# A change to a kernel

A Trainium2 kernel in raw Bass. Each change is traced through the code before it is run; then its result is given, and at the end why.

## The inputs

From the reference program:

~~~python
kernel_name = 'mk_xattn_ffn_d1_seqx_r8_8507f4'
~~~

The reference program's inputs, by name, type and shape:

~~~text
x: float32 [128, 64, 128]
ctx_1024: float32 [128, 64, 128]
L0_xattn_ig_kernel: float32 [384, 4]
L0_xattn_ig_bias: float32 [4]
L0_xattn_fg_kernel: float32 [384, 4]
L0_xattn_fg_bias: float32 [4]
L0_xattn_outnorm_weight: float32 [4, 32]
L0_ffn_ln_gamma: float32 [128]
L0_ffn_ln_beta: float32 [128]
L0_ffn_abel_w: float32 [128, 128]
L0_ffn_abel_b: float32 [128]
L0_ffn_moe_gate_w: float32 [128, 8]
L0_ffn_moe_gate_b: float32 [8]
L0_ffn_ew1: float32 [8, 128, 256]
L0_ffn_eb1: float32 [8, 256]
L0_ffn_ew2: float32 [8, 256, 128]
L0_ffn_eb2: float32 [8, 128]
L0_ffn_gens: float32 [3, 128, 128]
L0_ffn_gc_w: float32 [256, 1]
L0_ffn_gc_b: float32 [1]
~~~

## The kernel

This version passes the check below. Parts that the changes do not touch are left out, as marked.

~~~python
from contextlib import ExitStack
import concourse.bass as bass
from concourse import mybir
F32 = mybir.dt.float32
F32R = mybir.dt.float32r
BF16 = mybir.dt.bfloat16
ALU = mybir.AluOpType
ACT = mybir.ActivationFunctionType
AX_X = mybir.AxisListType.X
P = 128
S = 64
D = 128
NH = 4
DH = D // NH
SEQ = 8
C = 4
T = C * P
E = 8
HID = 256
HF = HID // P
WT_COL = 512 - P
EL_ROWS = 2 * NH + 4
V1 = DH + 1
EPS_NORM = 1e-5
EPS_HEAD = 1e-6
EPS_DEN = 1e-6
QK_SCALE = DH ** -0.5
NEG = -1e30
HALVINGS = 7
DEGREE = 8
NROT = 3
VECTOR_QUERY, VECTOR_ATTEND, VECTOR_NORM, VECTOR_ROUTE, VECTOR_MIX = 4, 5, 14, 14, 1
POOL_ATTEND, POOL_NORM, POOL_MIX = 1, 1, 1
POOL_EYES, POOL_XBD, POOL_STEPS = 3, 4, 16
JOBS, BIAS_JOB = 9, 5
def job_of(e):
    return e + (e > 4)
def job_bank(par, job):
    return 2 + (JOBS * par + job) % 2
class Links:
    def __init__(self, eng, sem, per_tile, tile):
        self.eng, self.sem, self.per_tile, self.base, self.n = eng, sem, per_tile, tile * per_tile, 0
    def __call__(self, ins):
        self.n += 1
        ins.then_inc(self.sem, 1)
        self.eng.wait_ge(self.sem, self.base + self.n)
    def end(self):
        assert self.n == self.per_tile, (self.n, self.per_tile)
def after(eng, sem, value):
    if not isinstance(value, int) or value > 0:
        eng.wait_ge(sem, value)
def build(nc, x, ctx_in, ig_w, ig_b, fg_w, fg_b, onorm_w, ln_g, ln_b, abel_w, abel_b, mg_w, mg_b,
          ew1, eb1, ew2, eb2, gens, gc_w, gc_b, out):
    TILES = x.shape[0] // SEQ
# ... lines 55 to 57 left out
    with ExitStack() as stack:
        def sb(name, shape, dt=F32):
            return stack.enter_context(nc.sbuf_tensor(name, shape, dt))
        def sem(name):
            return stack.enter_context(nc.semaphore(name))
        pa = stack.enter_context(nc.psum_tensor("pa", [P, 4, 512], F32))
        pb = stack.enter_context(nc.psum_tensor("pb", [P, 4, 512], F32))
# ... lines 65 to 76 left out
        w2r = sb("w2r", [P, E * HF, D])
# ... lines 78 to 80 left out
        b2t = sb("b2t", [P, C, E])
        b2m = sb("b2m", [32, C])
        b2b = sb("b2b", [32, C, D])
        b2p = sb("b2p", [96, C, D], F32R)
# ... lines 85 to 102 left out
        rot = sb("rot", [P, 2, D])
# ... lines 104 to 119 left out
        gt = sb("gt", [P, 2 * NH, C])
        gT = sb("gT", [32, P])
# ... lines 122 to 199 left out
        s_setup_v = sem("s_setup_v")
        s_ready_v = sem("s_ready_v")
        s_gat_ps = sem("s_gat_ps")
        s_exp_ps = sem("s_exp_ps")
        s_exp_t = sem("s_exp_t")
        s_exp_u = sem("s_exp_u")
        s_rot_ps = sem("s_rot_ps")
        s_rot = sem("s_rot")
        s_w2_ps = sem("s_w2_ps")
        s_w2t = sem("s_w2t")
        s_w2r = sem("s_w2r")
        s_b1_ps = sem("s_b1_ps")
        s_b1 = sem("s_b1")
        s_b2b = sem("s_b2b")
        s_x = [sem("s_x0"), sem("s_x1")]
        s_c = [sem("s_c0"), sem("s_c1")]
        s_v_query = sem("s_v_query")
        s_v_attend = sem("s_v_attend")
        s_v_route = sem("s_v_route")
        s_v_norm = sem("s_v_norm")
        s_v_mix = sem("s_v_mix")
        s_g_attend = sem("s_g_attend")
        s_g_norm = sem("s_g_norm")
        s_g_mix = sem("s_g_mix")
# ... lines 224 to 234 left out
        s_gT_ps = sem("s_gT_ps")
        s_gT = sem("s_gT")
# ... lines 237 to 250 left out
        s_hm = sem("s_hm")
# ... lines 252 to 287 left out
        EXP_STEPS = DEGREE - 1 + HALVINGS
        N_EARLY = 16 * 12
        block = stack.enter_context(nc.Block())
        @block.sync
        def _(sp):
# ... lines 293 to 304 left out
            def gate_rows(u):
                sp.wait_ge(s_gT, u + 1)
                for j in range(2):
                    sp.dma_start(gr[:, j, :], gT[16 * j:16 * j + 16, :].rearrange("r (b t) -> r b t", b=2)
                                 ).then_inc(s_gr, 16)
            def decay_rows(u):
                sp.wait_ge(s_gs, u + 1)
                sp.dma_start(el[0:2 * NH].bitcast(F32), gs[:, :].bitcast(F32)).then_inc(s_erow, 16)
                for b in range(2):
                    sp.dma_start(er[2 * NH + b:EL_ROWS:2].bitcast(F32), ms[b::2, :].bitcast(F32)
                                 ).then_inc(s_erow, 16)
# ... lines 316 to 320 left out
            def bcast(row, n):
                return row.rearrange("(a n) -> a n", a=1).broadcast_to([P, n])
# ... lines 323 to 346 left out
            gate_rows(1)
            def body(t, par, stored=True):
                load(t + 2, par)
                decay_rows(t + 1)
                if stored:
                    store(t - 2, par)
                gate_rows(t + 2)
# ... lines 354 to 364 left out
        def _(pool):
# ... lines 366 to 409 left out
            def carry():
                g.tensor_tensor(carrier[:, :], mhalf[0:1, 0:1], mhalf[0:1, 0:1], ALU.mult)
            def query_rstd(u):
                pool.wait_ge(s_xvar, u + 1)
                g.tensor_tensor(rstd[:, :], var[:, :], mhalf[:, 0:C], ALU.pow).then_inc(s_xrstd, 1)
# ... lines 415 to 424 left out
            def head_rstd(u):
                pool.wait_ge(s_hvar, u + 1)
                g.tensor_tensor(hrs[:, :], hvar[:, :], mhalf[:, :], ALU.pow).then_inc(s_hrs, 1)
# ... lines 428 to 446 left out
            def gate_abel(t, par):
                after(pool, s_zz, t)
                pool.wait_ge(s_ab, t + 1)
                g.tensor_tensor(z1[:, :, :], ab[:, par], gc1[:, :].unsqueeze(1).broadcast_to([P, C, D]), ALU.mult)
# ... lines 451 to 455 left out
            def mix_terms(t, par):
                g.tensor_tensor(diff[:, :, :], acc[:, par], ab[:, par], ALU.subtract)
                g.tensor_tensor(bab2[:, :, :], base[:, par], ab[:, par], ALU.add).then_inc(s_db, 1)
            def body(t, par, attend=True, norm=True, experts=True, mix=True):
                other = 1 - par
                link_a = Links(pool, s_g_attend, POOL_ATTEND, t + 2)
                link_n = Links(pool, s_g_norm, POOL_NORM, t + 1)
                link_m = Links(pool, s_g_mix, POOL_MIX, t - 1)
                if attend:
                    query_rstd(t + 2)
                if mix:
                    gate_sum(t - 1, other, link_m)
                if norm:
                    head_rstd(t + 1)
                    residual(t + 1, other, link_n)
                if attend:
                    values_split(t + 2, par, link_a)
                if norm:
                    norm_rstd(t + 1)
                if mix:
                    mix_terms(t - 1, other)
                if norm:
                    base_sum(t + 1, other)
                if experts:
                    gate_abel(t, par)
                for stage, link in ((attend, link_a), (norm, link_n), (mix, link_m)):
                    if stage:
                        link.end()
# ... lines 484 to 507 left out
        def _(act):
            a = nc.scalar
            def gelu(t, e):
                for f in range(HF):
                    act.wait_ge(s_h_ps, 16 * t + 2 * e + f + 1)
                    if e >= 2:
                        act.wait_ge(s_y_ps, JOBS * t + job_of(e - 2) + 1)
                    else:
                        after(act, s_y_ps, JOBS * (t - 1) + job_of(e + 6) + 1)
                    a.activation(hT[:, e % 2, f, :], pb[:, f, :], ACT.Gelu, bias=b1[:, e, f:f + 1]).then_inc(s_h, 1)
            def gelu_abel(t, par):
                act.wait_ge(s_abp, t + 1)
                after(act, s_db, t - 1)
                a.activation(ab[:, par], abp[:, :, :], ACT.Gelu).then_inc(s_ab, 1)
            def query_t(u):
                act.wait_ge(s_xqT_ps, u + 1)
                after(act, s_g_ps, u)
                for q in range(2):
                    ins = a.activation(xqT[:, 256 * q:256 * q + 256].rearrange("d (g b s) -> d b g s", g=2, b=2),
                                       pa[:, 0, 256 * q:256 * q + 256].rearrange("d (b g s) -> d b g s", b=2, g=2),
                                       ACT.Copy)
                ins.then_inc(s_xqT, 1)
            def query_heads(u):
                act.wait_ge(s_xqT, u + 1)
                after(act, s_qk, 2 * u)
                for h in range(NH):
                    rows = slice(DH * h, DH * h + DH)
                    ins = a.activation(xbd[rows, :, h, :], pa[rows, 0, :].rearrange("d (b s) -> d b s", b=SEQ),
                                       ACT.Copy)
                ins.then_inc(s_xbd, 1)
            def head_squares(u):
                act.wait_ge(s_hc, u + 1)
                a.activation(hsq[:, :, :], hc[:, :, :], ACT.Square).then_inc(s_hsq, 1)
            def log_sigmoid(u):
                act.wait_ge(s_gr, 32 * u + 32)
                a.activation(fabs[:, :], gr[:, 1, :], ACT.Abs).then_inc(s_fabs, 1)
                act.wait_ge(s_fabs, u + 1)
                a.activation(fexp[:, :], fabs[:, :], ACT.Exp, scale=-1.0).then_inc(s_fexp, 1)
                act.wait_ge(s_fexp, u + 1)
                a.activation(fln[:, :], fexp[:, :], ACT.Ln, bias=1.0).then_inc(s_fln, 1)
            def decay(u):
                act.wait_ge(s_enm_ps, u + 1)
                a.activation(enm[:, :, :].rearrange("p q n -> p (q n)"), pa[:, 2, 0:16], ACT.Exp,
                             scale=-1.0).then_inc(s_enm, 1)
                for n, q in enumerate((1, 0)):
                    act.wait_ge(s_e, 2 * u + n + 1)
                    a.activation(dm[:, 2 * q:2 * q + 2, :].rearrange("p k n -> p (k n)"), pa[:, 2 + q, :],
                                 ACT.Exp).then_inc(s_d, 1)
            def norm_t(u, par):
                act.wait_ge(s_yT_ps, u + 1)
                a.activation(xn[:, par, :], pa[:, 0, :], ACT.Identity, bias=lnb[:, 0:1],
                             scale=lng[:, 0:1]).then_inc(s_xn, 1)
            def route(u):
                act.wait_ge(s_dl, u + 1)
                a.activation(th[:, :], dl[:, :], ACT.Tanh, scale=0.5).then_inc(s_th, 1)
            def mix_gate(t):
                act.wait_ge(s_zs, t + 1)
                a.activation(zt[:, :], zs[:, :], ACT.Tanh, bias=hgcb[:, 0:1], scale=0.5).then_inc(s_zt, 1)
            def exp_square(n):
                act.wait_ge(s_exp_ps, n + 1)
                a.activation(um[:, (n + 1) % 2, :, :].rearrange("p r n -> p (r n)"), pb[:, 1, 0:NROT * P],
                             ACT.Copy).then_inc(s_exp_u, 1)
            def body(t, par, attend=True, norm=True, mix=True, routed=True):
                gelu(t, 0)
                if attend:
                    query_t(t + 2)
                if routed:
                    route(t)
                gelu(t, 1)
                gelu(t, 2)
                if norm:
                    head_squares(t + 1)
                if attend:
                    query_heads(t + 2)
                gelu(t, 3)
                gelu(t, 4)
                if attend:
                    log_sigmoid(t + 2)
                gelu(t, 5)
                if mix:
                    mix_gate(t - 1)
                gelu_abel(t, par)
                gelu(t, 6)
                if attend:
                    decay(t + 2)
                gelu(t, 7)
                if norm:
                    norm_t(t + 1, 1 - par)
            def second_weights(bank, n, dest, done):
                act.wait_ge(s_w2_ps, n + 1)
                a.activation(dest[:, 4 * (n % 4):4 * (n % 4) + 4, :].rearrange("p r n -> p (r n)"), pb[:, bank, :],
                             ACT.Copy).then_inc(done, 1)
            query_t(0)
            act.wait_ge(s_pool, POOL_XBD)
            query_heads(0)
            log_sigmoid(0)
            second_weights(2, 0, w2t, s_w2t)
            second_weights(3, 1, w2t, s_w2t)
            decay(0)
            act.wait_ge(s_w1, 16)
            a.activation(w1h[:, :, :], w1f[:, :, :], ACT.Copy).then_inc(s_w1h, 1)
            query_t(1)
            head_squares(0)
            query_heads(1)
            exp_square(7)
            second_weights(2, 2, w2t, s_w2t)
            second_weights(3, 3, w2t, s_w2t)
            log_sigmoid(1)
            exp_square(8)
            exp_square(9)
            act.wait_ge(s_early, N_EARLY)
            norm_t(0, 0)
            exp_square(10)
            exp_square(11)
            decay(1)
            exp_square(12)
            route(0)
            exp_square(13)
            second_weights(2, 6, w2r, s_w2r)
            second_weights(3, 7, w2r, s_w2r)
            act.wait_ge(s_ready_v, 1)
            body(0, 0, mix=False, routed=False)
            body(1, 1)
            with act.Fori(1, TILES // 2 - 1) as i:
                body(2 * i, 0)
                body(2 * i + 1, 1)
            body(TILES - 2, 0, attend=False)
            body(TILES - 1, 1, attend=False, norm=False)
            mix_gate(TILES - 1)
        @block.vector
        def _(dve):
            v = nc.vector
            g3 = "p r n -> p (r n)"
            steps = 0
            def step(ins):
# ... lines 643 to 646 left out
            def exp_start():
                dve.wait_ge(s_gens, 16)
                dve.wait_ge(s_pool, POOL_EYES)
                dve.wait_ge(s_gat_ps, 1)
                v.tensor_scalar(gat[:, :, :].rearrange(g3), pb[:, 0, 0:NROT * P], 2.0 ** -HALVINGS, None, ALU.mult)
                step(v.tensor_scalar(ga[:, :, :], ga[:, :, :], 2.0 ** -HALVINGS, None, ALU.mult))
                v.scalar_tensor_tensor(out=tm[:, 0], in0=ga[:, :, :], scalar=1.0 / DEGREE, in1=eye3[:, :, :],
                                       op0=ALU.mult, op1=ALU.add).then_inc(s_exp_t, 1)
                v.scalar_tensor_tensor(out=um[:, 0], in0=gat[:, :, :], scalar=1.0 / DEGREE, in1=eye3[:, :, :],
                                       op0=ALU.mult, op1=ALU.add).then_inc(s_exp_u, 1)
            def exp_step(n):
                dve.wait_ge(s_exp_ps, n + 1)
                tn = tm[:, (n + 1) % 2, :, :].rearrange(g3)
                un = um[:, (n + 1) % 2, :, :].rearrange(g3)
                k = DEGREE - 1 - n
                if k > 0:
                    v.scalar_tensor_tensor(out=tn, in0=pb[:, 0, 0:NROT * P], scalar=1.0 / k,
                                           in1=eye3[:, :, :].rearrange(g3), op0=ALU.mult,
                                           op1=ALU.add).then_inc(s_exp_t, 1)
                    v.scalar_tensor_tensor(out=un, in0=pb[:, 1, 0:NROT * P], scalar=1.0 / k,
                                           in1=eye3[:, :, :].rearrange(g3), op0=ALU.mult,
                                           op1=ALU.add).then_inc(s_exp_u, 1)
                else:
                    v.tensor_copy(tn, pb[:, 0, 0:NROT * P]).then_inc(s_exp_t, 1)
            def exp_end():
                for n in range(2):
                    dve.wait_ge(s_rot_ps, n + 1)
                    v.tensor_copy(rot[:, n, :], pb[:, 2 + n, 0:D]).then_inc(s_rot, 1)
            def biases_transposed():
                dve.wait_ge(s_b1_ps, 1)
                v.tensor_copy(b1[:, :, :].rearrange("p e f -> p (e f)"), pb[:, 2, 0:E * HF])
                v.tensor_copy(b2t[:, :, :], pb[:, 2, E * HF:E * HF + E].unsqueeze(1).broadcast_to([P, C, E])
                              ).then_inc(s_b1, 1)
            def expert_weights_turned():
                for n in range(2):
                    dve.wait_ge(s_w2_ps, 4 + n + 1)
                    v.tensor_copy(w2r[:, 4 * n:4 * n + 4, :].rearrange(g3), pb[:, n, :])
                dve.wait_ge(s_b1_ps, 2)
                v.tensor_tensor(b2b[:, :, :], pa[0:32, 1, 0:D].unsqueeze(1).broadcast_to([32, C, D]),
                                b2m[:, :].unsqueeze(2).broadcast_to([32, C, D]), ALU.mult).then_inc(s_b2b, 1)
                dve.wait_ge(s_b2b, 1)
                v.tensor_copy(b2p[0:32, :, :], b2b[:, :, :]).then_inc(s_b2b, 1)
                v.tensor_copy(b2p[32:64, :, :], b2b[:, :, :])
                dve.wait_ge(s_b2b, 2)
                v.tensor_tensor(b2p[64:96, :, :], b2b[:, :, :], b2p[0:32, :, :].bitcast(F32), ALU.subtract
                                ).then_inc(s_ready_v, 1)
            def gate_weights():
                dve.wait_ge(s_gate_w, 64)
                v.tensor_copy(wgq[:, :].rearrange("d (j h) -> d j h", j=2), wgr[:, 0])
                v.tensor_tensor(wgc[:, :].rearrange("d (j h) -> d j h", j=2), wgr[:, 1], wgr[:, 2],
                                ALU.add).then_inc(s_gates_v, 1)
            def fixed_rows():
                dve.wait_ge(s_pool, POOL_STEPS)
                v.tensor_copy(el[:, :, :, :], elc[:, :, :, :])
                v.tensor_copy(er[:, :, :, :], erc[:, :, :, :])
# ... lines 702 to 713 left out
            def query_stats(u, par, link):
                dve.wait_ge(s_x[par], 8 * (u - par) + 16)
                statistics(xs[:, par], link)
                v.tensor_scalar(var[:, :], vr[:, :], EPS_NORM, None, ALU.add).then_inc(s_xvar, 1)
            def query_norm(u, par):
                dve.wait_ge(s_xrstd, u + 1)
                after(dve, s_xqT_ps, u)
                for c in range(C):
                    ins = v.tensor_scalar(xq[:, c, :], xs[:, par, c, :], mean[:, c:c + 1], rstd[:, c:c + 1],
                                          ALU.subtract, ALU.mult)
                ins.then_inc(s_xq, 1)
            def context_t(u):
                dve.wait_ge(s_cT_ps, u + 1)
                after(dve, s_qk, 2 * u)
                v.tensor_copy(cT[:, :], pa[:, 1, :]).then_inc(s_cT, 1)
            def gates_plus_bias(u):
                dve.wait_ge(s_g_ps, u + 1)
                v.tensor_tensor(gt[:, :, :], pa[:, 2, 0:32].rearrange("p (n k) -> p n k", k=C),
                                bg[:, :, :].rearrange("p j h -> p (j h)").unsqueeze(2).broadcast_to([P, 2 * NH, C]),
                                ALU.add).then_inc(s_gt, 1)
            def gates_out(u):
                dve.wait_ge(s_gT_ps, u + 1)
                v.tensor_copy(gT[:, :], pa[0:32, 2, P:2 * P]).then_inc(s_gT, 1)
            def decay_rows(u, link):
                dve.wait_ge(s_fln, u + 1)
                link(v.scalar_tensor_tensor(out=lf[:, :], in0=gr[:, 1, :], scalar=0.0, in1=fln[:, :],
                                            op0=ALU.min, op1=ALU.subtract))
                link(v.tensor_tensor_scan(cum[:, :], ones_row[:, :], lf[:, :], 0.0, ALU.mult, ALU.add))
                link(v.tensor_tensor(av[:, :], gr[:, 0, :], cum[:, :], ALU.subtract))
                link(v.tensor_tensor_scan(mx[:, :], av[:, :], av[:, :], -3.0e38, ALU.max, ALU.max))
                v.tensor_tensor(mld[:, :], cum[:, :], mx[:, :], ALU.add).then_inc(s_mld, 1)
                v.tensor_copy(gs[0:32, :], av[:, :])
                link(v.tensor_scalar(ms[0:32, :], mx[:, :], -1.0, None, ALU.mult))
                v.tensor_tensor(gs[32:64, :], av[:, :], gs[0:32, :].bitcast(F32), ALU.subtract)
                v.scalar_tensor_tensor(out=ms[32:64, :], in0=mx[:, :], scalar=-1.0, in1=ms[0:32, :].bitcast(F32),
                                       op0=ALU.mult, op1=ALU.subtract).then_inc(s_gs, 1)
            def decayed(u):
                after(dve, s_pv, u)
                for n, q in enumerate((1, 0)):
                    dve.wait_ge(s_qk, 2 * u + n + 1)
# ... lines 754 to 758 left out
            def heads(u, link):
                dve.wait_ge(s_pv, u + 1)
                dve.wait_ge(s_enm, u + 1)
                hu = pa[:, 2:4, 0:2 * NH * V1].rearrange("p q (n d) -> p q n d", d=V1)
                link(v.scalar_tensor_tensor(out=den[:, :, :], in0=hu[:, :, :, DH], scalar=-1.0, in1=enm[:, :, :],
                                            op0=ALU.mult, op1=ALU.max))
                link(v.tensor_tensor(den[:, :, :], hu[:, :, :, DH], den[:, :, :], ALU.max))
                link(v.tensor_scalar(den[:, :, :], den[:, :, :], EPS_DEN, None, ALU.add))
                link(v.reciprocal(den[:, :, :], den[:, :, :]))
                for q in range(2):
                    ins = v.tensor_tensor(
                        hm[:, 2 * NH * q:2 * NH * q + 2 * NH, :].rearrange("p (b h) d -> p h b d", b=2),
                        hu[:, q, :, 0:DH].rearrange("p (h b) d -> p h b d", b=2),
                        den[:, q, :].rearrange("p (h b) -> p h b", b=2).unsqueeze(3).broadcast_to([P, NH, 2, DH]),
                        ALU.mult)
                ins.then_inc(s_hm, 1)
                dve.wait_ge(s_hm, u + 1)
                link(v.reduce_sum(hsum[:, :], hm[:, :, :], AX_X))
                link(v.tensor_scalar(hmean[:, :], hsum[:, :], -1.0 / DH, None, ALU.mult))
                v.tensor_tensor(hc[:, :, :], hm[:, :, :], hmean[:, :].unsqueeze(2).broadcast_to([P, C * NH, DH]),
                                ALU.add).then_inc(s_hc, 1)
            def head_variance(u, link):
                dve.wait_ge(s_hsq, u + 1)
                link(v.reduce_sum(hsum[:, :], hsq[:, :, :], AX_X))
                v.tensor_scalar(hvar[:, :], hsum[:, :], 1.0 / DH, EPS_HEAD, ALU.mult, ALU.add).then_inc(s_hvar, 1)
            def head_scale(u):
                dve.wait_ge(s_hrs, u + 1)
                v.tensor_tensor(ha[:, :, :], hc[:, :, :], hrs[:, :].unsqueeze(2).broadcast_to([P, C * NH, DH]),
                                ALU.mult).then_inc(s_ha, 1)
            def norm_stats(u, link):
                dve.wait_ge(s_x1, u + 1)
                statistics(x1, link)
                v.tensor_scalar(v2[:, :], vr[:, :], EPS_NORM, None, ALU.add).then_inc(s_v2, 1)
            def second_variance(u, link):
                dve.wait_ge(s_r1, u + 1)
                link(v.tensor_tensor(rr[:, :], r1[:, :], r1[:, :], ALU.mult))
                link(v.tensor_tensor(rr[:, :], rr[:, :], vr[:, :], ALU.mult))
                v.tensor_scalar(v2e[:, :], rr[:, :], EPS_NORM, None, ALU.add).then_inc(s_v2e, 1)
                v.scalar_tensor_tensor(out=nm[:, :], in0=mean[:, :], scalar=-1.0, in1=r1[:, :],
                                       op0=ALU.mult, op1=ALU.mult)
                v.tensor_scalar(p1[:, :], r1[:, :], 1.0, None, ALU.add).then_inc(s_nm, 1)
# ... lines 800 to 813 left out
                def row(m):
                    return m[:, :].unsqueeze(2).broadcast_to([P, C, E])
# ... lines 816 to 849 left out
            def weights_t(u):
                dve.wait_ge(s_wT_ps, u + 1)
                weights = pa[0:32, 3, WT_COL:WT_COL + P]
                v.tensor_copy(wT[0:32, :], weights).then_inc(s_wTh, 1)
                v.tensor_copy(wT[64:96, :], weights)
                dve.wait_ge(s_wTh, u + 1)
                v.tensor_tensor(wT[32:64, :], weights, wT[0:32, :].bitcast(F32), ALU.subtract).then_inc(s_wT, 1)
            def second_bias(t, par):
                dve.wait_ge(s_y, JOBS * t + BIAS_JOB)
                dve.wait_ge(s_y_ps, JOBS * t + BIAS_JOB + 1)
                v.tensor_tensor(acc[:, par], pb[:, job_bank(par, BIAS_JOB), :].rearrange("p (c d) -> p c d", c=C),
                                acc[:, par], ALU.add).then_inc(s_y, 1)
            def expert(t, par, e):
                job = job_of(e)
                if e == 0:
                    after(dve, s_db, t - 1)
                    dve.wait_ge(s_w, t + 1)
                else:
                    dve.wait_ge(s_y, JOBS * t + job)
                dve.wait_ge(s_y_ps, JOBS * t + job + 1)
                for c in range(C):
                    product, weight = pb[:, job_bank(par, job), D * c:D * c + D], wr[:, par, c, e:e + 1]
                    if e == 0:
                        ins = v.tensor_scalar(acc[:, par, c, :], product, weight, None, ALU.mult)
                    else:
                        ins = v.scalar_tensor_tensor(out=acc[:, par, c, :], in0=product, scalar=weight,
                                                     in1=acc[:, par, c, :], op0=ALU.mult, op1=ALU.add)
                ins.then_inc(s_y, 1)
            def mix_gate(t):
                dve.wait_ge(s_zz, t + 1)
                v.reduce_sum(zs[:, :], zz[:, :, :], AX_X).then_inc(s_zs, 1)
            def mixed(t, par, link):
# ... lines 882 to 888 left out
                ins.then_inc(s_res, 1)
            def turn(t, par, attend=True, route=True, experts=True):
                link_q = Links(dve, s_v_query, VECTOR_QUERY, t + 2)
                link_r = Links(dve, s_v_route, VECTOR_ROUTE, t)
# ... lines 893 to 899 left out
                if route:
                    first_expert(t, link_r)
                if experts:
                    expert(t - 1, 1 - par, 6)
                if attend:
                    context_t(t + 2)
                if route:
                    second_expert(t, link_r)
                if experts:
                    expert(t - 1, 1 - par, 7)
                if route:
                    expert_weights(t, par, link_r)
                    link_r.end()
            def main(t, par, attend=True, norm=True, mix=True):
                w, u, other = t + 2, t + 1, 1 - par
                link_a = Links(dve, s_v_attend, VECTOR_ATTEND, w)
                link_n = Links(dve, s_v_norm, VECTOR_NORM, u)
                link_m = Links(dve, s_v_mix, VECTOR_MIX, t - 1)
                if norm:
                    heads(u, link_n)
                expert(t, par, 0)
                if norm:
                    head_variance(u, link_n)
                if attend:
                    gates_plus_bias(w)
                expert(t, par, 1)
                if attend:
                    gates_out(w)
                if norm:
                    head_scale(u)
                expert(t, par, 2)
                weights_t(t)
                expert(t, par, 3)
                if norm:
                    norm_stats(u, link_n)
                if mix:
                    mix_gate(t - 1)
                if attend:
                    decay_rows(w, link_a)
                if norm:
                    second_variance(u, link_n)
                expert(t, par, 4)
                if norm:
                    norm_apply(u, link_n)
                second_bias(t, par)
                if attend:
                    decayed(w)
                expert(t, par, 5)
                if mix:
                    mixed(t - 1, other, link_m)
                for stage, link in ((attend, link_a), (norm, link_n), (mix, link_m)):
                    if stage:
                        link.end()
            link_a = Links(dve, s_v_attend, VECTOR_ATTEND, 0)
            query_stats(0, 0, Links(dve, s_v_query, VECTOR_QUERY, 0))
            query_norm(0, 0)
            exp_start()
            context_t(0)
            gate_weights()
            exp_step(0)
            gates_plus_bias(0)
            gates_out(0)
            exp_step(1)
            exp_step(2)
            fixed_rows()
            decay_rows(0, link_a)
            exp_step(3)
            query_stats(1, 1, Links(dve, s_v_query, VECTOR_QUERY, 1))
            query_norm(1, 1)
            decayed(0)
            exp_step(4)
            link_a.end()
            link_a = Links(dve, s_v_attend, VECTOR_ATTEND, 1)
            link_n = Links(dve, s_v_norm, VECTOR_NORM, 0)
            context_t(1)
            heads(0, link_n)
            exp_step(5)
            head_variance(0, link_n)
            gates_plus_bias(1)
            gates_out(1)
            exp_step(6)
            head_scale(0)
            exp_step(7)
            norm_stats(0, link_n)
            exp_step(8)
            second_variance(0, link_n)
            decay_rows(1, link_a)
            norm_apply(0, link_n)
            exp_step(9)
            link_r = Links(dve, s_v_route, VECTOR_ROUTE, 0)
            norm_split(0, 0, link_r)
            dve.wait_ge(s_early, N_EARLY)
            v.tensor_scalar(hgcb[:, :], gcb[:, :], 0.5, None, ALU.mult)
            exp_step(10)
            first_expert(0, link_r)
            biases_transposed()
            exp_step(11)
            exp_step(12)
            decayed(1)
            second_expert(0, link_r)
# ... lines 1000 to 1024 left out
        def _(pe):
            m = nc.tensor
            def exp_start():
                pe.wait_ge(s_gens, 16)
                pe.wait_ge(s_pool, 2)
                for n in range(NROT):
                    ins = m.transpose(pb[:, 0, P * n:P * n + P], ga[:, n, :], ident[:, :])
                ins.then_inc(s_gat_ps, 1)
            def exp_step(n):
                pe.wait_ge(s_exp_t, n + 1)
                pe.wait_ge(s_exp_u, n + 1)
                for r in range(NROT):
                    t_, u_ = tm[:, n % 2, r, :], um[:, n % 2, r, :]
                    squaring = n >= DEGREE - 1
                    m.matmul(pb[:, 0, P * r:P * r + P], u_ if squaring else gat[:, r, :], t_, start=True, stop=True)
                    ins = m.matmul(pb[:, 1, P * r:P * r + P], t_ if squaring else ga[:, r, :], u_,
                                   start=True, stop=True)
                ins.then_inc(s_exp_ps, 1)
            def exp_end():
                fin = EXP_STEPS % 2
                pe.wait_ge(s_b1, 1)
                pe.wait_ge(s_exp_t, EXP_STEPS + 1)
                pe.wait_ge(s_exp_u, EXP_STEPS + 1)
                m.matmul(pb[:, 2, 0:D], um[:, fin, 1, :], tm[:, fin, 2, :], start=True, stop=True).then_inc(s_rot_ps, 1)
                pe.wait_ge(s_rot, 1)
                m.matmul(pb[:, 3, 0:D], um[:, fin, 0, :], rot[:, 0, :], start=True, stop=True).then_inc(s_rot_ps, 1)
            def second_weights_t(half):
                pe.wait_ge(s_w2, 16)
                if half == 1:
                    pe.wait_ge(s_w2t, 2)
                for n in range(E):
                    ins = m.transpose(pb[:, 2 + n // 4, P * (n % 4):P * (n % 4) + P], w2s[:, E * half + n, :],
                                      ident[:, :])
                    if n % 4 == 3:
                        ins.then_inc(s_w2_ps, 1)
            def biases_t():
                pe.wait_ge(s_early, N_EARLY)
                pe.wait_ge(s_w2t, 4)
                m.transpose(pb[:, 2, 0:E * HF], b1row[:, :], ident[0:E * HF, 0:E * HF])
                m.transpose(pb[:, 2, E * HF:E * HF + E], b2s[:, :], ident[0:E, 0:E]).then_inc(s_b1_ps, 1)
            def expert_weights_turned():
                pe.wait_ge(s_rot, 2)
                for n in range(E * HF):
                    ins = m.matmul(pb[:, n // 4, P * (n % 4):P * (n % 4) + P], w2t[:, n, :], rot[:, 1, :],
                                   start=True, stop=True)
                    if n % 4 == 3:
                        ins.then_inc(s_w2_ps, 1)
                m.matmul(pa[0:32, 1, 0:D], b2t[:, :, :].rearrange("p c e -> p (c e)"), rot[:, 1, :],
                         start=True, stop=True).then_inc(s_b1_ps, 1)
            def transposes(u, par):
                pe.wait_ge(s_xq, u + 1)
                after(pe, s_ct, 2 * u)
                after(pe, s_abp, u - 1)
                for c in range(C):
                    ins = m.transpose(pa[:, 0, P * c:P * c + P], xq[:, c, :], ident[:, :])
                ins.then_inc(s_xqT_ps, 1)
                pe.wait_ge(s_c[par], 32 * (u - par) + 64)
                for k in range(C):
                    ins = m.transpose(pa[:, 1, P * k:P * k + P], cs[:, par, k, :], ident[:, :])
                ins.then_inc(s_cT_ps, 1)
            def gates(u):
                pe.wait_ge(s_xqT, u + 1)
                pe.wait_ge(s_cT, u + 1)
                after(pe, s_hm, u)
                for k in range(C):
                    out_ = pa[:, 2, 0:32].rearrange("p (n k) -> p k n", k=C)[:, k]
                    m.matmul(out_, xqT[:, P * k:P * k + P], wgq[:, :], start=True, stop=False)
                    ins = m.matmul(out_, cT[:, P * k:P * k + P], wgc[:, :], start=False, stop=True)
                ins.then_inc(s_g_ps, 1)
            def gates_t(u):
                pe.wait_ge(s_gt, u + 1)
                m.transpose(pa[0:32, 2, P:2 * P], gt[:, :, :].rearrange("p n k -> p (n k)"),
                            ident[:, :]).then_inc(s_gT_ps, 1)
            def scores(u):
                pe.wait_ge(s_xbd, u + 1)
                for q in (1, 0):
                    for g in range(2):
                        for b in range(2):
                            k = 2 * q + g
                            ins = m.matmul(pa[S * b:S * b + S, q, 256 * g:256 * g + 256],
                                           cT[:, P * k + S * b:P * k + S * b + S],
                                           xbd[:, 4 * q + 2 * b + g, :, :].rearrange("d h s -> d (h s)"),
                                           start=True, stop=True)
                    ins.then_inc(s_qk, 1)
            def exponents(u, q):
                if q == 1:
                    pe.wait_ge(s_mld, u + 1)
                    for g in range(2):
                        pick = ident[0:32, 0:32].rearrange("r (h q g b) -> r g q h b", h=NH, q=2, g=2)[:, g]
                        for n in range(2):
                            ins = m.matmul(pa[S * g:S * g + S, 2, 8 * n:8 * n + 8], mld[:, :], pick[:, n],
                                           start=True, stop=True)
                    ins.then_inc(s_enm_ps, 1)
                    pe.wait_ge(s_erow, 48 * u + 48)
                else:
                    pe.wait_ge(s_enm, u + 1)
                for g in range(2):
                    k = 2 * q + g
                    o = pa[:, 2 + q, 256 * g:256 * g + 256]
                    m.matmul(o, el[:, k].rearrange("r b t -> r (b t)"),
                             er[:, :, k, :], start=True, stop=False)
                    ins = m.matmul(o, ident_b[:, :], causal[:, :, :].rearrange("p h s -> p (h s)"),
                                   start=False, stop=True)
                ins.then_inc(s_e, 1)
            def values(u):
                pe.wait_ge(s_vbd, u + 1)
                for n, q in enumerate((1, 0)):
                    pe.wait_ge(s_ct, 2 * u + n + 1)
                    for g in range(2):
                        k = 2 * q + g
                        for h in range(NH):
                            ins = m.matmul(pa[S * g:S * g + S, 2 + q, 2 * V1 * h:2 * V1 * h + 2 * V1],
                                           ct[:, k, S * h:S * h + S],
                                           vbd[:, k, h].rearrange("p b d -> p (b d)"), start=True, stop=True)
                ins.then_inc(s_pv, 1)
            def norm_t(u):
                pe.wait_ge(s_yh, u + 1)
                for c in range(C):
                    ins = m.transpose(pa[:, 0, P * c:P * c + P], yh[:, c, :], ident[:, :])
                ins.then_inc(s_yT_ps, 1)
            def logits(u, par):
                pe.wait_ge(s_xn, u + 1)
                for c in range(C):
                    bank, col = (1, (D + E) * c) if c < 3 else (0, 0)
                    ins = m.matmul(pa[:, bank, col:col + D + E], xn[:, par, P * c:P * c + P], wabg[:, :],
                                   start=True, stop=True)
                ins.then_inc(s_lg_ps, 1)
            def weights_t(t, par):
                pe.wait_ge(s_w, t + 1)
                m.transpose(pa[0:32, 3, WT_COL:WT_COL + P], wr[:, par].rearrange("p c e -> p (c e)"),
                            ident[:, :]).then_inc(s_wT_ps, 1)
            def second_bias(t, par):
                pe.wait_ge(s_wT, t + 1)
                pe.wait_ge(s_y, JOBS * t + BIAS_JOB - 1)
                m.matmul(pb[:, job_bank(par, BIAS_JOB), :], wT[:, :], b2p[:, :, :].rearrange("r c d -> r (c d)"),
                         start=True, stop=True).then_inc(s_y_ps, 1)
            def hidden(t, par, e):
                if e == 0:
                    pe.wait_ge(s_xns, t + 1)
                for f in range(HF):
                    after(pe, s_h, 16 * t + max(0, 2 * e + f - 1))
                    cols = slice(P * f, P * f + P)
                    m.matmul(pb[:, f, :], w1l[:, e, cols], xnh[:, par, :], start=True, stop=False)
                    m.matmul(pb[:, f, :], w1h[:, e, cols], xnl[:, par, :], start=False, stop=False)
                    m.matmul(pb[:, f, :], w1h[:, e, cols], xnh[:, par, :], start=False,
                             stop=True).then_inc(s_h_ps, 1)
            def output(t, par, e):
                job = job_of(e)
                after(pe, s_y, JOBS * t + job - 1)
                pe.wait_ge(s_h, 16 * t + 2 * e + 2)
                for c in range(C):
                    for f in range(HF):
                        ins = m.matmul(pb[:, job_bank(par, job), D * c:D * c + D], hT[:, e % 2, f, P * c:P * c + P],
                                       w2r[:, HF * e + f, :], start=(f == 0), stop=(f == HF - 1))
                ins.then_inc(s_y_ps, 1)
            def body(t, par, attend=True, norm=True, experts=True):
                w, u, other = t + 2, t + 1, 1 - par
                if experts:
                    hidden(t, par, 0)
                if attend:
                    transposes(w, par)
                if experts:
                    hidden(t, par, 1)
                    output(t, par, 0)
                    hidden(t, par, 2)
                if attend:
                    gates(w)
                if experts:
                    output(t, par, 1)
                if attend:
                    gates_t(w)
                if experts:
                    hidden(t, par, 3)
                    output(t, par, 2)
                    weights_t(t, par)
                    hidden(t, par, 4)
                    output(t, par, 3)
                if attend:
                    scores(w)
                if experts:
                    hidden(t, par, 5)
                    output(t, par, 4)
                    hidden(t, par, 6)
                    second_bias(t, par)
                if attend:
                    exponents(w, 1)
                if experts:
                    output(t, par, 5)
                if attend:
                    exponents(w, 0)
                if experts:
                    hidden(t, par, 7)
                if attend:
                    values(w)
                if norm:
                    norm_t(u)
                if experts:
                    output(t, par, 6)
                if norm:
                    logits(u, other)
                if experts:
                    output(t, par, 7)
            pe.wait_ge(s_pool, 2)
            transposes(0, 0)
            exp_start()
            exp_step(0)
            pe.wait_ge(s_gates_v, 1)
            gates(0)
            gates_t(0)
            exp_step(1)
            scores(0)
            exp_step(2)
            second_weights_t(0)
            exp_step(3)
            pe.wait_ge(s_pool, POOL_STEPS)
            exponents(0, 1)
            exponents(0, 0)
            exp_step(4)
            values(0)
            transposes(1, 1)
            exp_step(5)
            gates(1)
            gates_t(1)
            exp_step(6)
            second_weights_t(1)
            exp_step(7)
            exp_step(8)
            exp_step(9)
            pe.wait_ge(s_xbd, 2)
            norm_t(0)
            exp_step(10)
            pe.wait_ge(s_early, N_EARLY)
            logits(0, 0)
            pe.wait_ge(s_abp, 1)
            scores(1)
            biases_t()
            exp_step(11)
            exponents(1, 1)
            exp_step(12)
            exponents(1, 0)
            exp_step(13)
            values(1)
            exp_end()
            expert_weights_turned()
            pe.wait_ge(s_ready_v, 1)
            pe.wait_ge(s_w2r, 2)
            pe.wait_ge(s_w1l, 1)
            body(0, 0)
            body(1, 1)
            with pe.Fori(1, TILES // 2 - 1) as i:
                body(2 * i, 0)
                body(2 * i + 1, 1)
            body(TILES - 2, 0, attend=False)
            body(TILES - 1, 1, attend=False, norm=False)
_INS = ['x', 'ctx_1024', 'L0_xattn_ig_kernel', 'L0_xattn_ig_bias', 'L0_xattn_fg_kernel', 'L0_xattn_fg_bias',
# ... lines 1280 to 1282 left out
def kernel(**inputs):
# ... lines 1284 to 1289 left out
    for name in _INS:
        a = _np.ascontiguousarray(inputs[name])
        arrays[f"in_{name}_dram"] = a
        args.append(nc.dram_tensor(f"in_{name}_dram", a.shape, _mybir.dt.from_np(a.dtype), kind="ExternalInput").ap())
    shape = inputs["x"].shape
    args.append(nc.dram_tensor("out_0_dram", shape, _mybir.dt.float32, kind="ExternalOutput").ap())
# ... lines 1296 to 1299 left out
~~~

## The check

Each version is built for the chip and then run in the instruction-level simulator with its race detector on. The run must end, and the outputs must be finite and agree with the reference within bounds. A version can fail by a data race, a semaphore race, a deadlock, NaN or inf, wrong values, a read of memory that it has not written, or a refusal by the build. The simulator fills memory that was never written with NaN and refuses most reads of bytes that still belong to an earlier tile.

## Change 1, to the kernel above

~~~diff
--- before.py
+++ after.py
@@ -211,6 +211,8 @@
         s_b1_ps = sem("s_b1_ps")
         s_b1 = sem("s_b1")
         s_b2b = sem("s_b2b")
+        s_b2h = sem("s_b2h")
+        s_b2l = sem("s_b2l")
         s_x = [sem("s_x0"), sem("s_x1")]
         s_c = [sem("s_c0"), sem("s_c1")]
         s_v_query = sem("s_v_query")
@@ -535,6 +537,9 @@
                     ins = a.activation(xbd[rows, :, h, :], pa[rows, 0, :].rearrange("d (b s) -> d b s", b=SEQ),
                                        ACT.Copy)
                 ins.then_inc(s_xbd, 1)
+            def gates_out(u):
+                act.wait_ge(s_gT_ps, u + 1)
+                a.activation(gT[:, :], pa[0:32, 2, P:2 * P], ACT.Copy).then_inc(s_gT, 1)
             def head_squares(u):
                 act.wait_ge(s_hc, u + 1)
                 a.activation(hsq[:, :, :], hc[:, :, :], ACT.Square).then_inc(s_hsq, 1)
@@ -574,15 +579,17 @@
                 if routed:
                     route(t)
                 gelu(t, 1)
+                if attend:
+                    gates_out(t + 2)
                 gelu(t, 2)
                 if norm:
                     head_squares(t + 1)
                 if attend:
                     query_heads(t + 2)
                 gelu(t, 3)
+                if attend:
+                    log_sigmoid(t + 2)
                 gelu(t, 4)
-                if attend:
-                    log_sigmoid(t + 2)
                 gelu(t, 5)
                 if mix:
                     mix_gate(t - 1)
@@ -600,6 +607,7 @@
             query_t(0)
             act.wait_ge(s_pool, POOL_XBD)
             query_heads(0)
+            gates_out(0)
             log_sigmoid(0)
             second_weights(2, 0, w2t, s_w2t)
             second_weights(3, 1, w2t, s_w2t)
@@ -607,6 +615,7 @@
             act.wait_ge(s_w1, 16)
             a.activation(w1h[:, :, :], w1f[:, :, :], ACT.Copy).then_inc(s_w1h, 1)
             query_t(1)
+            gates_out(1)
             head_squares(0)
             query_heads(1)
             exp_square(7)
@@ -625,7 +634,10 @@
             exp_square(13)
             second_weights(2, 6, w2r, s_w2r)
             second_weights(3, 7, w2r, s_w2r)
-            act.wait_ge(s_ready_v, 1)
+            act.wait_ge(s_b2b, 1)
+            a.activation(b2p[0:32, :, :], b2b[:, :, :], ACT.Copy).then_inc(s_b2h, 1)
+            a.activation(b2p[32:64, :, :], b2b[:, :, :], ACT.Copy).then_inc(s_b2h, 1)
+            act.wait_ge(s_b1, 1)
             body(0, 0, mix=False, routed=False)
             body(1, 1)
             with act.Fori(1, TILES // 2 - 1) as i:
@@ -680,16 +692,13 @@
             def expert_weights_turned():
                 for n in range(2):
                     dve.wait_ge(s_w2_ps, 4 + n + 1)
-                    v.tensor_copy(w2r[:, 4 * n:4 * n + 4, :].rearrange(g3), pb[:, n, :])
+                    v.tensor_copy(w2r[:, 4 * n:4 * n + 4, :].rearrange(g3), pb[:, n, :]).then_inc(s_ready_v, 1)
                 dve.wait_ge(s_b1_ps, 2)
                 v.tensor_tensor(b2b[:, :, :], pa[0:32, 1, 0:D].unsqueeze(1).broadcast_to([32, C, D]),
                                 b2m[:, :].unsqueeze(2).broadcast_to([32, C, D]), ALU.mult).then_inc(s_b2b, 1)
-                dve.wait_ge(s_b2b, 1)
-                v.tensor_copy(b2p[0:32, :, :], b2b[:, :, :]).then_inc(s_b2b, 1)
-                v.tensor_copy(b2p[32:64, :, :], b2b[:, :, :])
-                dve.wait_ge(s_b2b, 2)
+                dve.wait_ge(s_b2h, 1)
                 v.tensor_tensor(b2p[64:96, :, :], b2b[:, :, :], b2p[0:32, :, :].bitcast(F32), ALU.subtract
-                                ).then_inc(s_ready_v, 1)
+                                ).then_inc(s_b2l, 1)
             def gate_weights():
                 dve.wait_ge(s_gate_w, 64)
                 v.tensor_copy(wgq[:, :].rearrange("d (j h) -> d j h", j=2), wgr[:, 0])
@@ -731,9 +740,6 @@
                 v.tensor_tensor(gt[:, :, :], pa[:, 2, 0:32].rearrange("p (n k) -> p n k", k=C),
                                 bg[:, :, :].rearrange("p j h -> p (j h)").unsqueeze(2).broadcast_to([P, 2 * NH, C]),
                                 ALU.add).then_inc(s_gt, 1)
-            def gates_out(u):
-                dve.wait_ge(s_gT_ps, u + 1)
-                v.tensor_copy(gT[:, :], pa[0:32, 2, P:2 * P]).then_inc(s_gT, 1)
             def decay_rows(u, link):
                 dve.wait_ge(s_fln, u + 1)
                 link(v.scalar_tensor_tensor(out=lf[:, :], in0=gr[:, 1, :], scalar=0.0, in1=fln[:, :],
@@ -915,27 +921,25 @@
                 link_a = Links(dve, s_v_attend, VECTOR_ATTEND, w)
                 link_n = Links(dve, s_v_norm, VECTOR_NORM, u)
                 link_m = Links(dve, s_v_mix, VECTOR_MIX, t - 1)
+                if attend:
+                    gates_plus_bias(w)
                 if norm:
                     heads(u, link_n)
                 expert(t, par, 0)
                 if norm:
                     head_variance(u, link_n)
-                if attend:
-                    gates_plus_bias(w)
                 expert(t, par, 1)
-                if attend:
-                    gates_out(w)
                 if norm:
                     head_scale(u)
                 expert(t, par, 2)
                 weights_t(t)
                 expert(t, par, 3)
+                if attend:
+                    decay_rows(w, link_a)
                 if norm:
                     norm_stats(u, link_n)
                 if mix:
                     mix_gate(t - 1)
-                if attend:
-                    decay_rows(w, link_a)
                 if norm:
                     second_variance(u, link_n)
                 expert(t, par, 4)
@@ -958,7 +962,6 @@
             gate_weights()
             exp_step(0)
             gates_plus_bias(0)
-            gates_out(0)
             exp_step(1)
             exp_step(2)
             fixed_rows()
@@ -976,7 +979,6 @@
             exp_step(5)
             head_variance(0, link_n)
             gates_plus_bias(1)
-            gates_out(1)
             exp_step(6)
             head_scale(0)
             exp_step(7)
@@ -1154,6 +1156,8 @@
                 m.transpose(pa[0:32, 3, WT_COL:WT_COL + P], wr[:, par].rearrange("p c e -> p (c e)"),
                             ident[:, :]).then_inc(s_wT_ps, 1)
             def second_bias(t, par):
+                pe.wait_ge(s_b2h, 2)
+                pe.wait_ge(s_b2l, 1)
                 pe.wait_ge(s_wT, t + 1)
                 pe.wait_ge(s_y, JOBS * t + BIAS_JOB - 1)
                 m.matmul(pb[:, job_bank(par, BIAS_JOB), :], wT[:, :], b2p[:, :, :].rearrange("r c d -> r (c d)"),
@@ -1186,13 +1190,14 @@
                 if experts:
                     hidden(t, par, 1)
                     output(t, par, 0)
-                    hidden(t, par, 2)
                 if attend:
                     gates(w)
                 if experts:
+                    hidden(t, par, 2)
+                if attend:
+                    gates_t(w)
+                if experts:
                     output(t, par, 1)
-                if attend:
-                    gates_t(w)
                 if experts:
                     hidden(t, par, 3)
                     output(t, par, 2)
@@ -1266,7 +1271,7 @@
             values(1)
             exp_end()
             expert_weights_turned()
-            pe.wait_ge(s_ready_v, 1)
+            pe.wait_ge(s_ready_v, 2)
             pe.wait_ge(s_w2r, 2)
             pe.wait_ge(s_w1l, 1)
             body(0, 0)
~~~

### Trace

1. Hunks in order.
- Two semaphores are added, `s_b2h` and `s_b2l`.
- ACT gains `gates_out(u)`: it waits `s_gT_ps`, reads `pa[0:32, 2, P:2P]`, writes `gT` and increments `s_gT`.
- ACT body: `gates_out(t + 2)` goes after `gelu(t, 1)`; `log_sigmoid(t + 2)` moves ahead of `gelu(t, 4)`.
- ACT prologue: `gates_out(0)` and `gates_out(1)` are added.
- ACT before `body(0, 0)`: the wait on `s_ready_v` becomes a wait on `s_b2b`, two copies into `b2p[0:32]` and `b2p[32:64]`, and a wait on `s_b1`.
- DVE `expert_weights_turned`: both `w2r` copies increment `s_ready_v`; the two `b2p` copies are removed; the subtract waits `s_b2h` and increments `s_b2l`.
- DVE `gates_out` is removed, with its calls in `main` and the prologue.
- DVE `main`: `gates_plus_bias(w)` moves ahead of `heads(u)`; `decay_rows(w)` moves ahead of `norm_stats`.
- PE `second_bias` waits `s_b2h` 2 and `s_b2l` 1.
- PE body: `gates(w)` comes before `hidden(t, par, 2)`, and `gates_t(w)` before `output(t, par, 1)`.
- PE prologue: `s_ready_v` is awaited at 2.

2. `gates_out` on ACT: operands. It reads 32 partitions by 128 fp32 of PSUM and writes SBUF from partition 0. The Trainium skill's PSUM page lets ScalarE read PSUM at any element-aligned address. Legal.

3. Could ACT overwrite `gT` while the DMA of `gate_rows(u-1)` still reads it? `log_sigmoid(u-1)` on ACT waits `s_gr` at `32 * (u-1) + 32`, the full count of both DMAs. In the prologue the order is `gates_out(0)`, `log_sigmoid(0)`, `gates_out(1)`, `log_sigmoid(1)`, then `gates_out(2)` in `body(0)`. Each rewrite follows the wait for the previous rows.

4. Could PE rewrite bank 2 of `pa` during the ACT read? The next bank 2 writer is `exponents(u, 1)`, which waits `s_mld`. That comes from `decay_rows(u)`, which waits `s_fln`, which follows `s_gr`, which follows `s_gT`. The chain contains the ACT read's own increment, so bank 2 is safe there.

5. `b2p` across the two engines. DVE increments `s_b2b` to 1 and waits `s_b2h` 1. ACT waits `s_b2b` 1 and writes `b2p[0:32]`, then `b2p[32:64]`. DVE subtracts and increments `s_b2l`. PE waits `s_b2h` 2 and `s_b2l` 1 before its matmul over 96 rows, so all three parts are written. ACT reaches this after `second_weights(3, 7)`, which needs `s_w2_ps` 8, and PE posts that without waiting for DVE's later work. No cycle here.

6. `s_ready_v`: its two increments are the copies of banks 0 and 1 of `pb` into `w2r`. PE waits for 2 before `hidden(0, 0, 0)` rewrites those banks. ACT's `second_weights` 6 and 7 cover banks 2 and 3 through `s_w2r` 2. For `b1`, ACT waits `s_b1` 1, placed on the DVE instruction just after the `b1` copy; the VectorE queue is strict FIFO, as the Trainium skill's TensorE page says.

7. `pa[0:32, 1, 0:D]`, read by DVE for `b2b`, is no longer covered by PE's `s_ready_v` wait. The next printed bank 1 write is `transposes(2, 0)`, which waits `s_xq` 3, from `query_norm(2, 0)` on DVE. Where that call is issued is in left-out lines (`turn` and the main calls), so the ordering cannot be settled from the print and no finding rests on it.

8. `main` on DVE with `gates_plus_bias(w)` first. Does its wait need something DVE issues later? At t = 0: w = 2, u = 1.
- `gates_plus_bias(2)` executes `dve.wait_ge(s_g_ps, u + 1)` with u = 2, so `s_g_ps >= 3`.
- `s_g_ps` is incremented once per `gates` call. Prologue `gates(0)` and `gates(1)` give 2, so the third increment is `gates(2)` in PE `body(0, 0)`.
- `gates(2)` executes `after(pe, s_hm, u)`, so PE waits `s_hm >= 2`.
- `s_hm` is incremented only by `ins.then_inc(s_hm, 1)` in `heads`, once per call. Prologue `heads(0)` gives 1; `heads(1)` gives 2.
- `heads(1)` is now issued by DVE in `main(0)` after `gates_plus_bias(2)`.

9. Test whether anything breaks that circle. The diff leaves `after(pe, s_hm, u)` in place. That wait guards real storage: `heads(u)` reads `pa[:, 2:4, ...]`, and `gates(w)` writes `pa[:, 2, 0:32]` in the same bank.

Could left-out prologue lines call `heads(1)` early? `main` with `norm` calls `heads(u, link_n)` itself, and `heads` then waits `s_hm` at `u + 1`. `link_n.end()` demands 14 links for that tile, of which `heads` supplies 6, so the printed `main` performs `heads(1)` itself. The old order, `heads(u)`, `expert(t, par, 0)`, `head_variance`, `gates_plus_bias(w)`, put the increment first; the new order reverses it.

10. A middle trip, t = 4: DVE waits `s_g_ps >= 7`, from `gates(6)`. PE waits there for `s_hm >= 6`, from `heads(5)`, which is behind DVE's wait. The same circle holds for every t with both `attend` and `norm`, so the first one already stops the run. With `attend=False`, at the last tiles, the call is absent, but those are never reached.

11. Remaining moves. On PE, `gates(w)` now precedes `hidden(t, par, 2)`, so PE stalls after `output(0, 0, 0)`. ACT then waits in `gates_out(2)` for `s_gT_ps` 3, which follows `s_gt` 3, which DVE cannot produce. ACT joins the stall without causing it. `decay_rows(w)` ahead of `norm_stats` waits `s_fln` from `log_sigmoid(t + 2)`, now after `gelu(t, 3)`. `gelu(t, 3)` waits `s_y_ps` for job 1, needing on DVE only work issued earlier; that move alone forms no cycle.

12. Weighing. The bank 1 question in step 7 is unsettled and rests on unseen lines. The circle of steps 8 to 10 is certain on every schedule: DVE at `s_g_ps >= 3`, PE at `s_hm >= 2`, each owed by an instruction queued behind the other's wait. The forecast is that the prologue finishes and the run hangs in the first `main` and `body` pair.

Verdict before the run: it deadlocks (chance of passing: 3 in 100).

### Result

The version deadlocked.

~~~text
DeadlockException: Deadlock detected!
simulate(): machine quiescent with 24 timeline(s) still parked — deadlock:
  core 0 I-1355: parked on SemWait { wait: SyncWait { sync_type: semaphore, id: 166, ant_name: Some("s_hsq"), wait_mode: sem_ge_imm, wait_value: Some(1), wait_reg: None }, receive_overhead_ns: 7 }
  core 0 I-2955: parked on SemWait { wait: SyncWait { sync_type: semaphore, id: 147, ant_name: Some("s_gt"), wait_mode: sem_ge_imm, wait_value: Some(2), wait_reg: None }, receive_overhead_ns: 29 }
[cut]
~~~

## Trying a fix

The run stops in the prologue, before the `main` circle of steps 8 to 10. `s_hsq` >= 1 is DVE's wait in `head_variance(0)`; `s_gt` >= 2 is PE's in `gates_t(1)`. The added ACT call `gates_out(1)` precedes `head_squares(0)` and waits `s_gT_ps` 2, which `gates_t(1)` posts. That needs `gates_plus_bias(1)`, queued on DVE behind `head_variance(0)`, which needs `head_squares(0)`. ACT must post the squares first, so `gates_out(1)` goes directly after them, still behind `log_sigmoid(0)`. In `main` the same slip needs `heads(u)` before `gates_plus_bias(w)`, for `s_hm`. Directly after `heads(u)` is the place: ACT's `gates_out` precedes `head_squares`, so behind `head_variance` the prologue's circle would return.

~~~diff
--- before.py
+++ after.py
@@ -616,6 +616,6 @@
             a.activation(w1h[:, :, :], w1f[:, :, :], ACT.Copy).then_inc(s_w1h, 1)
             query_t(1)
+            head_squares(0)
             gates_out(1)
-            head_squares(0)
             query_heads(1)
             exp_square(7)
@@ -922,8 +922,8 @@
                 link_n = Links(dve, s_v_norm, VECTOR_NORM, u)
                 link_m = Links(dve, s_v_mix, VECTOR_MIX, t - 1)
-                if attend:
-                    gates_plus_bias(w)
                 if norm:
                     heads(u, link_n)
+                if attend:
+                    gates_plus_bias(w)
                 expert(t, par, 0)
                 if norm:
~~~

Both circles open: `head_squares(0)` needs only `heads(0)`, and `gates(w)` gets `s_hm` before DVE waits on `s_g_ps`. `gates_plus_bias(w)` still precedes `head_variance(u)`, so ACT can pass `gates_out` to the squares. No semaphore count or buffer changes. The main risk is the read of `pa[0:32, 1, 0:D]` from step 7, likely ordered by `query_norm(2, 0)` being issued later on DVE in left-out lines; unseen waits are a smaller one. Chance of passing: 85 in 100.

The patched version failed with a data race.

~~~text
PsumBankConflict: PSUM bank conflict (core 0): PE WRITE(pa) and the earlier DVE READ(pa) both use PSUM bank 1, partitions 0-31, and nothing orders them: the earlier instruction is DVE instruction #164 and engine PE is only synchronized with DVE instructions through #163. Two engines may not access one 2048-byte PSUM bank within the same 32-partition quadrant at the same time, reads included and whether or not their bytes overlap (here partitions 0-31 on DVE and 0-127 on PE): the bank is one single-ported RAM per partition and the hardware does not arbitrate. On trn2 the NEFF runs to completion and NRT reports TRAINIUM_NC_ERROR_TYPE_PSUM_COLLISION (NRT_EXEC_COMPLETED_WITH_ERR, code 1004), a colliding read can return corrupted data and a colliding Activation or DVE write is mostly dropped; measured for every pairing of a PE write, an Activation read or write and a DVE read or write in one block, clean across quadrants and across banks. Order the two with a semaphore wait, or put them on different banks. (neuron-cc's scheduler fences such pairs, in a pass concourse does not run; Tile se
~~~

### A second try, on top of the first

The first deadlock is gone, and a fault that it hid shows: the unsettled point of step 7. DVE #164 reads `pa` bank 1, partitions 0-31, which fits the `b2b` product in `expert_weights_turned`. PE is ordered only through #163, which fits the second `w2r` copy: it brings `s_ready_v` to 2, the count the change made PE await. The write over partitions 0-127 is likely `transposes(2, 0)`, whose `s_xq` 3 then likely comes from a left-out call issued before #164. Formerly `s_ready_v` stood on the last `b2p` subtraction and covered the read. PE has to await `s_b2b` 1, which the reader posts. Before `body(0, 0)` that covers every later bank 1 write; inside `transposes` it would also block tiles 0 and 1.

~~~diff
--- before.py
+++ after.py
@@ -1273,4 +1273,5 @@
             expert_weights_turned()
             pe.wait_ge(s_ready_v, 2)
+            pe.wait_ge(s_b2b, 1)
             pe.wait_ge(s_w2r, 2)
             pe.wait_ge(s_w1l, 1)
~~~

`s_b2b` is now incremented once, by the reading instruction, and its inputs, `s_w2_ps` 6 and `s_b1_ps` 2, are posted by PE before the new wait, so no circle forms. PE still has no direct wait on the increments of the `b2p` copies or the subtraction until `second_bias`. Remaining risk is another access that the old `s_ready_v` wait covered in left-out lines, or a circle in the body; the printed queues show neither. Chance of passing: 88 in 100.

The patched version passed the check.

The passing result confirms that PE is now ordered after the `b2b` read; the patched version was not run on a chip. The patch cures both the hang and the bank race, but gives up PE's start before that product. The `main` hunk was never run alone. The first forecast's "likely ordered by `query_norm(2, 0)`" guessed at left-out lines; the second run showed the read unordered. That the write is the one in `transposes(2, 0)`, and that the call that posts `s_xq` 3 is issued before #164, are inferences: the place of that call is in left-out lines.

## Why change 1 failed

The rule comes from the code: a wait whose only increment is queued behind a wait that depends on it never ends. Before the change the same DVE order was safe: `gates_out(1)` stood on DVE after `gates_plus_bias(1)`, so ACT went from `query_t(1)` straight to `head_squares(0)`. The Trainium skill's PSUM page states that ScalarE and VectorE queues are strict FIFO, so a chip would hang too.

The second fault has its own rule: an increment on a compute instruction covers that instruction and the earlier compute instructions in that queue, never a later one. When `s_ready_v` moved up to the `w2r` copies, the DVE accesses behind them, up to the old increment, lost PE's cover. Each of these that conflicts with a later PE access needs another ordering.

The trace in hindsight. The forecast reached the outcome by a wrong cause. Steps 8 and 9 decided it with the `s_g_ps`/`s_hm` circle in `main`. That circle is in the printed code, but the run never reached it, and the first try removed it together with the prologue's.

Step 12, "the prologue finishes", is false, and so is its forecast that the run hangs in the first `main` and `body` pair. Step 10, "the first one already stops the run", is false for the same reason. The stall that step 11 places after `output(0, 0, 0)` is not reached either, and its "ACT joins the stall without causing it" does not hold for this hang, where ACT's `gates_out(1)` is a link of the circle. Step 5 looked for a prologue circle only around `b2p`, and no step ran the ACT, DVE and PE queues against each other around `gates_out(1)`; step 3 listed `gates_out(1)` only for overwriting `gT`.

Step 7 rightly saw that the `b2b` read had lost PE's wait, and left the doubt open because it rested on left-out lines. The second run turned that doubt into a real fault, and the patched version closes it with `pe.wait_ge(s_b2b, 1)` before the bodies.

To carry over. When a step moves to another engine's queue, trace the hand-written prologue as well as the loop body: for each wait now ahead of existing work there, follow its producers back and check that none is queued behind that work's result. When an increment moves to an earlier instruction, list what it used to cover and find another ordering for each access that still conflicts with the waiting engine's later work.
